# A change to a kernel

A Trainium2 kernel in raw Bass. Each change is traced through the code before it is run; then its result is given, and at the end why.

## The inputs

The reference program's inputs, by name, type and shape:

~~~text
L0_attn_a_x: float32 [2, 1024, 256]
L0_attn_a_Wq: float32 [256, 256]
L0_attn_a_Wk: float32 [256, 64]
L0_attn_a_Wv: float32 [256, 64]
L0_attn_a_Wo: float32 [256, 256]
L0_attn_a_b_out: float32 [256]
L0_attn_b_W_in: float32 [768, 256]
L0_attn_b_b_in: float32 [768]
L0_attn_b_W_out: float32 [256, 256]
L0_attn_b_b_out: float32 [256]
L0_ffn_Wr: float32 [256, 4]
L0_ffn_br: float32 [4]
L0_ffn_Wg: float32 [4, 256, 1024]
L0_ffn_Wu: float32 [4, 256, 1024]
L0_ffn_Wd: float32 [4, 1024, 256]
L1_attn_a_Wq: float32 [256, 256]
L1_attn_a_bq: float32 [256]
L1_attn_a_Wk: float32 [256, 256]
L1_attn_a_bk: float32 [256]
L1_attn_a_Wv: float32 [256, 256]
L1_attn_a_bv: float32 [256]
L1_attn_a_Wo: float32 [256, 256]
L1_attn_a_bo: float32 [256]
L1_attn_b_Wq: float32 [256, 256]
L1_attn_b_bq: float32 [256]
L1_attn_b_Wk: float32 [64, 256]
L1_attn_b_bk: float32 [64]
L1_attn_b_Wv: float32 [64, 256]
L1_attn_b_bv: float32 [64]
L1_attn_b_Wo: float32 [256, 256]
L1_attn_b_bo: float32 [256]
L1_ffn_gate_w: float32 [256, 8]
L1_ffn_w_gate: float32 [8, 256, 176]
L1_ffn_w_up: float32 [8, 256, 176]
L1_ffn_w_down: float32 [8, 176, 256]
L1_ffn_sw_gate: float32 [256, 352]
L1_ffn_sw_up: float32 [256, 352]
L1_ffn_sw_down: float32 [352, 256]
~~~

## The kernel

This version passes the check below. Parts that the changes do not touch are left out, as marked.

~~~python
from contextlib import ExitStack
import concourse.bass as bass
from concourse import mybir
ALU = mybir.AluOpType
ACT = mybir.ActivationFunctionType
AX_X = mybir.AxisListType.X
F32 = mybir.dt.float32
BF16 = mybir.dt.bfloat16
U32 = mybir.dt.uint32
P = 128
D = 256
FT = D // P
NB, SEQ = 2, 1024
NTOK = NB * SEQ
NT = NTOK // P
BT = SEQ // P
NG = NT // 4
LN_EPS = 1e-5
L1_TILES = 2 * NT + 8 - 1
RING = 3
GQ = 4
QK_COLS = D + D // GQ
NEG = -1e30
# ... lines 24 to 44 stand in the diff
        self.x = self.sb("x_res", [P, NT, D], F32)
        self.yn = self.sb("y_norm", [P, NT, D], F32)
        self.yt = self.sb("y_t", [P, FT, NTOK], F32)
        self.cx_pad = self.sb("ctx", [P, NT * D + D], F32)
        self.cx = self.cx_pad[:, 0:NT * D]
        self.stats = self.sb("ln_stats", [P, NT, 6], F32)
        self.mv = self.sb("ln_mv", [P, NT, 2], F32)
        self.rstd = self.sb("ln_rstd", [P, NT], F32)
        self.vareps = self.sb("ln_vareps", [P, NT], F32)
        self.mhalf = self.sb("minus_half", [P, NT], F32)
        self.half = self.sb("plus_half", [P, NT], F32)
        self.identf = self.sb("identf", [P, P], F32)
        self.identb = self.sb("identb", [P, P], BF16)
        self.region = {"w": self.sb("region_w", [P, 24576], F32), "a": self.sb("region_a", [P, 11450], F32)}
        self.psum = ctx.enter_context(nc.psum_tensor("psum", [P, 8, 512], F32))
        self.bank = [self.psum[:, i, :] for i in range(8)]
        self.sorted = nc.dram_tensor("sorted_rows", [L1_TILES * P, D], F32, kind="Internal").ap()
        self.results = nc.dram_tensor("result_rows", [L1_TILES * P, D], F32, kind="Internal").ap()
        self.zeros_out = self.sem("zeros_out")
    def sb(self, name, shape, dt):
        return self.ctx.enter_context(self.nc.sbuf_tensor(name, shape, dt))
    def sem(self, name):
        return self.ctx.enter_context(self.nc.semaphore(name))
# ... lines 68 to 71 left out
class Carve:
    def __init__(self, region, at=0):
        self.region, self.at = region, at
    def take(self, free, dt=F32, parts=P):
        n = 1
        for f in free:
            n *= f
        words = n if dt == F32 else (n + 1) // 2
        v = self.region[0:parts, self.at:self.at + words]
        self.at += words
        assert self.at <= self.region.shape[1], self.at
        if dt != F32:
            v = v.bitcast(dt)
        if len(free) == 2:
            v = v.rearrange("p (a b) -> p a b", a=free[0])
        if len(free) == 3:
            v = v.rearrange("p (a b c) -> p a b c", a=free[0], b=free[1])
        return v
# ... lines 90 to 92 left out
class Counted:
    def __init__(self, sem, base):
        self.sem, self.base = sem, base
    def at(self, n):
        return n + self.base if self.base else n
class Stage:
    def count(self, c, kind, **totals):
        counted = []
        for name, total in totals.items():
            key = f"{kind}_{name}"
            sem, base = c.counted.get(key) or (c.sem(key), 0)
            counted.append(Counted(sem, base))
# ... lines 105 to 113 left out
class Start(Stage):
    def __init__(self, c, x, identf, identb):
        self.c, self.x_dram, self.identf, self.identb = c, x, identf, identb
        self.x_in = [c.sem(f"x_in{g}") for g in range(NG)]
        self.const_in = c.sem("const_in")
        self.consts = c.sem("consts_set")
        self.zeros = c.cx_pad[:, NT * D:NT * D + D]
    def sync(self, sp):
# ... lines 122 to 125 left out
        sp.dma_start(c.identf[:, :], self.identf).then_inc(self.const_in, 16)
# ... lines 127 to 142 left out
class LayerNorm(Stage):
    def __init__(self, c, k, before):
        self.c, self.k, self.before = c, k, before
        self.stat = c.shared_sem("ln_stat")
        self.aggr = c.shared_sem("ln_aggr")
        self.veps = c.shared_sem("ln_veps")
        self.rstd = c.shared_sem("ln_rstd")
        self.norm = c.shared_sem("ln_norm")
        self.turned = c.shared_sem("ln_turned")
        self.yt0 = c.shared_sem("ln_yt0")
        self.yt1 = c.shared_sem("ln_yt1")
# ... lines 154 to 158 left out
    def vector(self, dve):
# ... lines 160 to 166 left out
        def normalize(g):
            dve.wait_ge(self.rstd, NG * k + g + 1)
            for t in range(4 * g, 4 * g + 4):
                dve.tensor_scalar(c.yn[:, t, :], c.x[:, t, :], c.mv[:, t, 0:1], c.rstd[:, t:t + 1],
                                  ALU.subtract, ALU.mult).then_inc(self.norm, 1)
# ... lines 172 to 206 left out
    def scalar(self, act):
        c, k = self.c, self.k
        for g in range(NG):
            act.wait_ge(self.turned, FT * (NG * k + g) + 1)
            act.activation(c.yt[:, 0, 512 * g:512 * g + 512], c.bank[4 + 2 * (g % 2)][:, :],
                           ACT.Copy).then_inc(self.yt0, 1)
class Project(Stage):
    def __init__(self, c, k, source, w, before):
        self.c, self.k, self.source, self.w, self.before = c, k, source, w, before
        self.turned = c.shared_sem("project_turned")
        self.ot0 = c.shared_sem("project_ot0")
        self.ot1 = c.shared_sem("project_ot1")
        self.prod = c.shared_sem("project_prod")
        self.added = c.shared_sem("project_added")
# ... lines 221 to 247 left out
    def scalar(self, act):
        c, k = self.c, self.k
        for g in range(NG):
            act.wait_ge(self.turned, FT * (NG * k + g) + 1)
            act.activation(c.yt[:, 0, 512 * g:512 * g + 512], c.bank[4 + 2 * (g % 2)][:, :],
                           ACT.Copy).then_inc(self.ot0, 1)
# ... lines 254 to 270 left out
        eng.wait_ge(self.added, NT * self.k + 4 * g + 4)
class Attention(Stage):
    def __init__(self, c, name, ln, hd, w, wo, tables, bias, bias_out, mask_q, identb, side_loads, late_loads):
        self.c, self.ln, self.hd = c, ln, hd
        self.nkv = D // GQ // hd
        self.units = NB * self.nkv
# ... lines 277 to 282 stand in the diff
        self.max_at = 64 if self.srows <= 64 else 0
        self.copies = (0, 64) if self.max_at else (0,)
        assert self.srows <= P
        nc = c.nc
        self.q_dram = nc.dram_tensor(name + "_q", [3, NB * D, SEQ], BF16, kind="Internal").ap()
        self.k_dram = nc.dram_tensor(name + "_k", [3, NB * D // GQ, SEQ], BF16, kind="Internal").ap()
        r = Carve(c.region["a"])
        self.wo = r.take([FT, D])
        self.v = r.take([self.units, BT, hd])
# ... lines 292 to 295 left out
        self.kp = [r.take([SEQ], BF16) for _ in range(SLOTS)]
        self.vp = [r.take([BT, 32]) for _ in range(SLOTS)]
        self.mparts = [r.take([4, P], BF16) for _ in range(2)]
        self.mneg = [r.take([4, GQ]) for _ in range(2)]
        self.mrest = [r.take([4, GQ]) for _ in range(2)]
        self.mrows = [r.take([512], BF16) for _ in range(2)]
        self.rden = [r.take([4, GQ]) for _ in range(2)]
        yn, yt = Carve(c.yn.rearrange("p t d -> p (t d)")), Carve(c.yt[:, 0, :])
        self.qp_words = [at.take([GQ * SEQ // 2]) for at in (yn, yn, yt)]
        self.qp = [words.bitcast(BF16).rearrange("p (h t) -> p h t", h=GQ) for words in self.qp_words]
        both = r.at
        self.w = r.take([FT, 3 * P])
        self.cos = r.take([BT, hd])
        self.sin = r.take([BT, hd])
        self.bias = r.take([3 * P])
        cx = Carve(c.cx)
        self.rot = [cx.take([QK_COLS]) for _ in range(2)]
        self.rotb = [cx.take([QK_COLS]) for _ in range(2)]
        self.qk = [cx.take([QK_COLS]) for _ in range(4)]
# ... lines 315 to 324 stand in the diff
         self.pads, self.vp_in, self.ring, self.ring_done, self.m_neg, self.m_in0, self.m_in1,
         self.st, self.exp, self.masked, self.pv, self.acc_out, self.den, self.biased) = \
            self.count(c, "attn", w_in=64, wo_in=16 * (5 if self.max_at else 3),
            q_in=16 * len(self.terms) * len(self.copies) * u, k_in=48 * len(self.copies) * u, prod=NT, rotm=3 * NT if hd == 8 else NT + 1,
            qk_done=NT, v_done=NT, turned=3 * NG, part1=3 * NG, rest_done=3 * NG, part2=3 * NG, part3=3 * NG,
            parts_out0=16 * NG, parts_out1=16 * NG, parts_out2=16 * NG, pads=2 + self.slot_pads * SLOTS, vp_in=u, ring=RING_UNIT * u,
            ring_done=RING_UNIT * u, m_neg=8 * u, m_in0=16 * u, m_in1=16 * u,
            st=len(STEPS) * u, exp=len(STEPS) * u, masked=BT * u, pv=len(COLS) * u, acc_out=2 * u, den=2 * u,
# ... lines 333 to 341 left out
    def every_unit(self, eng, unit, ahead=1):
        unit(0, 0, left=self.units - 1)
        rounds = (self.units - 1 - ahead) // SLOTS
        with eng.Fori(0, rounds) as k:
            for i in range(1, SLOTS + 1):
                unit(k * SLOTS + i, i % SLOTS, left=ahead)
        for u in range(1 + rounds * SLOTS, self.units):
            unit(u, u % SLOTS, left=self.units - 1 - u)
# ... lines 350 to 373 stand in the diff
        return 2 * (self.ring_turn_max(u if isinstance(u, int) else 2, half) % 2)
    def turn_out_bank(self, u, half):
        return 2 * (self.ring_turn_out(u if isinstance(u, int) else 2, half) % 2)
    def in_ring(self, eng, item):
        eng.wait_ge(self.ring.sem, self.ring.at(item + 1))
    def out_of_ring(self, eng, item):
        eng.wait_ge(self.ring_done.sem, self.ring_done.at(item + 1))
    def sync(self, sp):
        d, hd = self.dram, self.hd
        for dst, src in ((self.w, d["w"].rearrange("(f p) n -> p f n", p=P)),
# ... lines 384 to 386 left out
            sp.dma_start(dst, src).then_inc(self.w_in.sem, 16)
        for dst, src in ((self.wo, d["wo"].rearrange("(f p) n -> p f n", p=P)),
                         (self.bias_out, d["bias_out"].partition_broadcast(P)),
                         (self.mq, d["mq"])):
            sp.dma_start(dst, src).then_inc(self.wo_in.sem, 16)
        if self.max_at:
            sp.dma_start(self.mq_low[64:P], d["mq"][0:64, :]).then_inc(self.wo_in.sem, 16)
            sp.dma_start(self.ident_low[64:P], d["identb"][0:64, :]).then_inc(self.wo_in.sem, 16)
        def load(u, slot):
# ... lines 396 to 406 left out
        def load_max(u, half, slot):
            self.out_of_ring(sp, self.ring_turn_max(u, half))
            sp.dma_start(self.qp[slot][self.krows:self.srows, :, 512 * half:512 * half + 512],
                         self.mrows[half][0:3 * GQ, :]).then_inc(self.m_in[half].sem, 16)
        for n in range(3 * NG):
# ... lines 412 to 414 left out
            if f < FT:
                dst = self.q_dram[:, b * D + P * f:b * D + P * f + P, at:at + 512]
            else:
                dst = self.k_dram[:, b * rows:b * rows + rows, at:at + 512]
# ... lines 419 to 432 left out
        sp.wait_ge(self.pads.sem, self.pads.at(2 + self.slot_pads * SLOTS))
# ... lines 434 to 443 left out
        if self.late_loads:
            sp.wait_ge(self.pv.sem, self.pv.at(self.units * len(COLS)))
        for late in self.late_loads:
            late(sp)
    def gpsimd(self, pool):
        c, hd = self.c, self.hd
        self.ln.ready(pool, NG - 1)
        pads = [(parts, 0.0) for parts in self.mparts]
        for slot in range(SLOTS):
# ... lines 453 to 465 left out
        pool.wait_ge(self.wo_in.sem, self.wo_in.at(16 * (5 if self.max_at else 3)))
# ... lines 467 to 470 left out
        def copy_v(u, slot):
            pool.tensor_copy(self.vp[slot][:, :, 0:hd],
                             v_flat[:, bass.ds(u * (BT * hd), BT * hd)].rearrange("p (b d) -> p b d", d=hd))\
                .then_inc(self.vp_in.sem, 1)
        def split_max(u, half):
            neg, rest = self.mneg[half], self.mrest[half]
            part = [self.mparts[half][:, :, GQ * i:GQ * i + GQ] for i in range(3)]
            done = u * 8 + 4 * half
            self.out_of_ring(pool, self.ring_max(u, len(MAX_STEPS) - 1 if half else 7))
            if not (isinstance(u, int) and u == 0):
                self.in_ring(pool, self.ring_turn_max(u - 1, half))
            pool.nop(nofuse=True)
            pool.tensor_copy(part[0], neg).then_inc(self.m_neg.sem, 1)
            pool.wait_ge(self.m_neg.sem, self.m_neg.at(done + 1))
            pool.tensor_tensor(rest, neg, part[0], ALU.subtract).then_inc(self.m_neg.sem, 1)
            pool.wait_ge(self.m_neg.sem, self.m_neg.at(done + 2))
            pool.nop(nofuse=True)
            pool.tensor_copy(part[1], rest).then_inc(self.m_neg.sem, 1)
            pool.wait_ge(self.m_neg.sem, self.m_neg.at(done + 3))
            pool.tensor_tensor(part[2], rest, part[1], ALU.subtract).then_inc(self.m_neg.sem, 1)
            pool.wait_ge(self.m_neg.sem, self.m_neg.at(done + 4))
        def unit(u, slot, left):
            first = isinstance(u, int) and u == 0
            for s, (i, j, col) in enumerate(STEPS):
                if i == j:
                    p = self.p[col % P_RING][:, :, i % 4, :]
                    pool.wait_ge(self.exp.sem, self.exp.at(u * len(STEPS) + (s + 1)))
                    pool.nop(nofuse=True)
                    pool.affine_select(p, p, pattern=[[0, GQ], [1, P]],
                                       channel_multiplier=-1, base=0, compare_op=ALU.is_ge, fill=0.0)\
# ... lines 501 to 507 stand in the diff
                    split_max(u + 1, 0)
            if left:
                split_max(u + 1, 1)
        pool.wait_ge(self.v_done.sem, self.v_done.at(NT))
        pool.wait_ge(self.pads.sem, self.pads.at(2 + self.slot_pads * SLOTS))
# ... lines 513 to 515 left out
    def vector(self, dve):
        c, hd = self.c, self.hd
        heads = QK_COLS // hd
        by_head = lambda z: z.rearrange("p (n d) -> p n d", d=hd)
        dve.wait_ge(self.w_in.sem, self.w_in.at(64))
        if hd != 8:
            dve.tensor_tensor(self.cos, self.cos, self.sin, ALU.add).then_inc(self.rotm.sem, 1)
        def rotate(t):
            bt = t % BT
# ... lines 525 to 529 left out
            v = self.v[:, (t // BT) * self.nkv:(t // BT + 1) * self.nkv, bt, :]
# ... lines 531 to 563 left out
        for g in range(NG + 1):
            if g < NG:
                for t in range(4 * g, 4 * g + 4):
                    rotate(t)
            if g:
                for i in range(4):
                    if i < 3:
# ... lines 571 to 590 stand in the diff
                dve.wait_ge(self.m_in[half].sem, self.m_in[half].at(u * 16))
            dve.tensor_copy(self.mrows[half][0:3 * GQ, :],
                            c.bank[self.turn_max_bank(u, half)][0:3 * GQ, 0:256].bitcast(BF16))\
                .then_inc(self.ring_done.sem, 1)
        def normalize(u, half):
            z = c.bank[self.turn_out_bank(u, half)].rearrange("p (i h e) -> p i h e", i=4, e=32)
            at = u * (GQ * hd) + (u // self.nkv) * (BT * D - D) + 4 * half * D
            dst = c.cx_pad[:, bass.ds(at, 4 * D)].rearrange("p (i n) -> p i n", i=4)[:, :, 0:GQ * hd]
            self.in_ring(dve, self.ring_turn_out(u, half))
            dve.reciprocal(self.rden[half], z[:, :, :, hd]).then_inc(self.den.sem, 1)
            dve.wait_ge(self.den.sem, self.den.at(u * 2 + half + 1))
# ... lines 602 to 629 stand in the diff
    def scalar(self, act):
        c = self.c
        def first(n):
            rows = P if n % 3 < FT else QK_COLS - D
            act.wait_ge(self.turned.sem, self.turned.at(n + 1))
            if n >= 3:
                act.wait_ge(self.parts_out[n % 3].sem, self.parts_out[n % 3].at(16 * (n // 3)))
            act.activation(self.parts[n % 3][0:rows, 0, :], c.bank[4 + n % 4][0:rows, :], ACT.Copy)\
                .then_inc(self.part1.sem, 1)
        def second(n):
            rows = P if n % 3 < FT else QK_COLS - D
            act.wait_ge(self.rest_done.sem, self.rest_done.at(n + 1))
            act.activation(self.parts[n % 3][0:rows, 1, :], self.rest[n % 2][0:rows], ACT.Copy)\
                .then_inc(self.part2.sem, 1)
        for g in range(NG):
            for i in range(4):
                if i < 3:
                    first(3 * g + i)
                if i:
                    second(3 * g + i - 1)
# ... lines 650 to 658 stand in the diff
                act.wait_ge(self.st.sem, self.st.at(u * len(STEPS) + s + 1))
                if not (first and col < P_RING):
                    act.wait_ge(self.pv.sem, self.pv.at(u * len(COLS) + (col + 1 - P_RING)))
# ... lines 662 to 670 stand in the diff
    def tensor(self, pe):
        c, hd = self.c, self.hd
        pe.wait_ge(self.w_in.sem, self.w_in.at(64))
        def turn(g):
            pe.wait_ge(self.qk_done.sem, self.qk_done.at(4 * g + 4))
            self.ln.ready(pe, NG - 1)
            for f in range(3):
# ... lines 678 to 681 left out
                for q in range(4):
                    mm = pe.transpose(c.bank[4 + n % 4][0:rows, P * q:P * q + P],
                                      self.qk[q][:, P * f:P * f + rows], c.identf[:, :])
                mm.then_inc(self.turned.sem, 1)
        for g in range(NG):
            self.ln.ready(pe, g)
            for t in range(4 * g, 4 * g + 4):
                if t >= 4:
                    pe.wait_ge(self.rotm.sem, self.rotm.at(3 * (t - 3) if hd == 8 else t - 2))
# ... lines 691 to 699 left out
        pe.wait_ge(self.rotm.sem, self.rotm.at(3 * NT if hd == 8 else NT + 1))
        pe.wait_ge(self.wo_in.sem, self.wo_in.at(16 * (5 if self.max_at else 3)))
        def max_scores(u, k, slot):
# ... lines 703 to 710 left out
            for b in range(2):
                bank = c.bank[self.ring_bank(u, k) + b]
                head = h + b if half == 0 else h
                q = qp[lo_row:hi_row, head, P * i:P * i + P]
                lo = 512 * b * half
                n = min(512, (i + 1) * P - lo)
                diag = half == 0 or b == 1
                mm = pe.matmul(bank[:, 0:n], q, kp[lo_row:hi_row, lo:lo + n], start=True, stop=not diag,
                               skip_group_check=True)
                if diag and self.max_at:
# ... lines 721 to 728 left out
        def turn_max(u, half):
            pe.wait_ge(self.m_neg.sem, self.m_neg.at(u * 8 + (4 * half + 4)))
            self.out_of_ring(pe, self.ring_turn_max(u, half) - 2)
            for i in range(4):
                mm = pe.transpose(c.bank[self.turn_max_bank(u, half)].bitcast(BF16)[:, P * i:P * i + P],
                                  self.mparts[half][:, i, :], c.identb[:, :])
            mm.then_inc(self.ring.sem, 1)
        def turn_out(u, half):
            pe.wait_ge(self.acc_out.sem, self.acc_out.at(u * 2 + half + 1))
# ... lines 738 to 744 stand in the diff
            if s == 0 or s == 10:
                rows_in = self.m_in[0 if s == 0 else 1]
                pe.wait_ge(rows_in.sem, rows_in.at((u + 1) * 16))
            if not (first and s < 3):
                pe.wait_ge(self.exp.sem, self.exp.at(u * len(STEPS) + (s - 2)))
            bank = c.bank[ST_BANKS[s % 3]]
            mm = pe.matmul(bank[:, :], self.kp[slot][0:self.srows, P * j:P * j + P],
# ... lines 752 to 797 stand in the diff
        for k in range(8, 12):
# ... lines 799 to 805 stand in the diff
    def finished(self, pe, g):
        if g == 0:
            self.out_of_ring(pe, RING_UNIT * self.units - 1)
class Routing(Stage):
    def __init__(self, c, kind, ln, experts, top, w, bias, const, carve, **more):
# ... lines 811 to 813 left out
        assert experts * (NT + 1) <= 512 and self.tiles <= L1_TILES
        r, e = carve, experts
        late = Carve(c.region["a"], c.region["a"].shape[1] - 2 * top * NT)
        self.weight = [late.take([NT]) for _ in range(top)]
        self.placei = [late.take([NT]).bitcast(U32) for _ in range(top)]
        self.w = r.take([FT, e])
        self.b = r.take([e])
        self.order = r.take([e])
        t = lambda: r.take([NT, e])
        self.z, self.pr, self.left, self.eq, self.place = t(), t(), t(), t(), t()
        self.hit = [t() for _ in range(top)]
# ... lines 825 to 847 left out
    def sync(self, sp):
# ... lines 849 to 852 left out
        for dst, src in ((self.lower, q["lower"]), (self.ones, q["ones"]),
                         (self.edges, q["edges"].partition_broadcast(P)),
                         (self.numbers, q["numbers"][0:self.tiles].partition_broadcast(P))):
            sp.dma_start(dst, src).then_inc(self.const_in.sem, 16)
    def w_loaded(self, eng):
        eng.wait_ge(self.w_in.sem, self.w_in.at(32 if self.dram_b is not None else 16))
    def gpsimd(self, pool):
        for e in range(self.e):
            pool.memset(self.order[:, e:e + 1], float(self.e - e)).then_inc(self.orders.sem, 1)
# ... lines 862 to 874 left out
    def scalar(self, act):
        act.wait_ge(self.prod.sem, self.prod.at(1))
        act.activation(self.logits, self.c.bank[2][:, :], ACT.Copy).then_inc(self.logits_set.sem, 1)
        act.wait_ge(self.shifted.sem, self.shifted.at(1))
        act.activation(self.pr, self.z, ACT.Exp).then_inc(self.exp.sem, 1)
# ... lines 880 to 883 left out
    def choose(self, dve):
# ... lines 885 to 897 left out
        dve.wait_ge(self.exp.sem, self.exp.at(1))
# ... lines 899 to 902 left out
        left = self.pr
        for k in range(self.top):
# ... lines 905 to 910 left out
            if k + 1 < self.top:
# ... lines 912 to 914 left out
                left = self.left
# ... lines 916 to 920 left out
        e, before = self.e, self.c.bank[3]
# ... lines 922 to 931 left out
    def find_places(self, dve):
        e = self.e
        then = self.then
        before = self.c.bank[3][:, 0:e * (NT + 1)].rearrange("p (t e) -> p t e", e=e)
# ... lines 936 to 945 left out
        for k in range(self.top):
            then(dve, dve.tensor_tensor(self.eq, self.place, self.hit[k], ALU.mult))
            then(dve, dve.tensor_reduce(self.placef, self.eq, AX_X, ALU.add))
            dve.tensor_copy(self.placei[k], self.placef).then_inc(self.places.sem, 1)
            if k + 1 < self.top:
                dve.wait_ge(self.places.sem, self.places.at(k + 1))
# ... lines 952 to 955 left out
    def scatter(self, pool):
        c = self.c
        pool.wait_ge(self.places.sem, self.places.at(self.top))
# ... lines 959 to 985 left out
class Routed(Routing):
    def __init__(self, c, ln, experts, weights, w, bias, const, carve):
        tiles = NT + experts - 1
        super().__init__(
            c, "routed", ln, experts, 1, w, bias, const, carve, y_in=16 * tiles, y_turned=tiles, y_set=tiles,
            gprod=2 * tiles, uprod=2 * tiles, silu=2 * tiles, h_done=2 * tiles, h_turned=2 * tiles, ht0=tiles,
            ht1=tiles, down=tiles, o_set=tiles, o_out=16 * tiles, gathered0=64, gathered1=64, gathered2=64,
            gathered3=64, added=NT)
        (self.y_in, self.y_turned, self.y_set, self.gprod, self.uprod, self.silu, self.h_done, self.h_turned,
         self.ht0, self.ht1, self.down, self.o_set, self.o_out, *gathered, added) = self.more
        self.gathered, self.added, self.back = gathered, [added], [c.yn]
        self.weights, self.hidden = weights, weights.hidden // experts
        self.wg, self.wu = weights.wg, weights.wu
        self.wd = weights.wd.rearrange("p j d -> p (j d)")
        assert self.hidden == 1024
        r = carve
        self.y = r.take([D])
        self.yt = r.take([FT, P])
        self.g = r.take([self.hidden])
        self.h = r.take([self.hidden])
        self.ht = r.take([self.hidden // P, P])
        self.o = r.take([D])
# ... lines 1008 to 1036 left out
    def tensor(self, pe):
# ... lines 1038 to 1064 left out
        def down(k, first):
# ... lines 1066 to 1070 left out
            last = self.hidden // P - 1
# ... lines 1072 to 1089 left out
    def scalar(self, act):
        super().scalar(act)
        c = self.c
        def out(k, first):
# ... lines 1094 to 1096 left out
            act.activation(self.o, c.bank[7][:, 0:D], ACT.Copy).then_inc(self.o_set.sem, 1)
# ... lines 1098 to 1134 left out
class TopTwo(Routing):
    def __init__(self, c, ln, experts, weights, w, const, carve):
# ... lines 1137 to 1153 left out
        take = lambda free: [r.take(free) for _ in range(RING)]
# ... lines 1155 to 1198 left out
    def region_free(self, eng):
        for slot in self.o_out:
            eng.wait_ge(slot.sem, slot.at(16 * (self.tiles // RING)))
    def shared_steps(self, groups, up, down):
        m = self.weights.shared_tiles
        lo, hi = groups[0] * m, groups[-1] * m + m
# ... lines 1205 to 1282 left out
    def scalar(self, act):
# ... lines 1284 to 1294 left out
        def out(i, j, k):
# ... lines 1296 to 1298 left out
            act.activation(self.o[j], self.o_bank, ACT.Copy).then_inc(self.o_set.sem, 1)
# ... lines 1300 to 1354 left out
class KeyedSum(Stage):
    def __init__(self, c, name, ln, w, bias, cos, sin, wo, bias_out):
        self.c, self.ln = c, ln
        self.dram = (w, bias, cos, sin, wo, bias_out)
        r = Carve(c.region["a"])
        self.w = r.take([FT, 3 * D])
        self.bias = r.take([3 * D])
        self.cos = r.take([BT, P])
        self.sin = r.take([BT, P])
        self.wo = r.take([FT, D])
        self.bias_out = r.take([D])
        self.k = r.take([NT, D])
        self.ta = [r.take([2, P]) for _ in range(2)]
        self.tb = [r.take([2, P]) for _ in range(2)]
        self.ws = [r.take([FT, D]) for _ in range(NB)]
        self.ones = r.take([1])
        self.ss = r.take([NT])
        self.norm = r.take([NT])
        self.rnorm = r.take([NT])
        (self.w_in, self.prod, self.lin, self.v_done, self.cosm, self.sinm, self.rot, self.square, self.root,
         self.floor, self.rec, self.kv, self.sums, self.scaled, self.xy, self.biased, self.one) = (
            c.sem(f"{name}_{n}") for n in
            "w_in prod lin v_done cosm sinm rot square root floor rec kv sums scaled xy biased one".split())
    def sync(self, sp):
        w, bias, cos, sin, wo, bias_out = self.dram
        for dst, src in ((self.w, w.rearrange("(f p) n -> p f n", p=P)), (self.bias, bias.partition_broadcast(P)),
# ... lines 1381 to 1384 left out
            sp.dma_start(dst, src).then_inc(self.w_in, 16)
    def gpsimd(self, pool):
# ... lines 1387 to 1394 left out
        def root(b):
            s = slice(b * BT, b * BT + BT)
            pool.wait_ge(self.square, (b + 1) * BT)
# ... lines 1398 to 1409 left out
    def tensor(self, pe):
# ... lines 1411 to 1424 left out
        for b in range(NB):
            pe.wait_ge(self.kv, (b + 1) * BT)
# ... lines 1427 to 1440 left out
    def vector(self, dve):
# ... lines 1442 to 1454 left out
        for t in range(NT):
# ... lines 1456 to 1474 left out
            if t == BT + 1:
                dve.wait_ge(self.v_done, BT)
# ... lines 1477 to 1493 left out
class LinearAttention(Stage):
    HEAD = 16
    EPS = 1e-6
    def __init__(self, c, name, ln, wq, wkv, bq, bkv, wo, bo, decay, block, member, at):
        self.c, self.ln = c, ln
        self.dram = (wq, wkv, bq, bkv, wo, bo, decay, block, member)
        r = Carve(c.region["a"])
        self.wq = r.take([FT, D])
        self.wkv = r.take([FT, 2 * D])
        self.wo = r.take([FT, D])
        self.bq = r.take([FT])
        self.bkv = r.take([2 * D])
        self.bo = r.take([D])
        self.decay = r.take([BT])
        self.block = r.take([P])
        self.member = r.take([P // self.HEAD])
        self.kt = [r.take([D]) for _ in range(2)]
        self.nh = P // self.HEAD
        self.bd = [r.take([FT, P + self.nh]) for _ in range(NB)]
        self.den = [r.take([FT, self.nh]) for _ in range(2)]
        self.rden = [r.take([FT, self.nh]) for _ in range(2)]
        self.k = r.take([NT, D])
        r = Carve(c.region["w"], at)
        self.v = r.take([NT, FT, P + 1])
        self.qt = r.take([FT, NTOK])
        (self.w_in, self.qprod, self.q_done, self.kvprod, self.k_lin, self.v_done, self.k_done, self.one,
         self.sums, self.bd_done, self.outp, self.dn, self.rc, self.rd, self.o_done, self.biased) = (
            c.sem(f"{name}_{n}") for n in
            "w_in qprod q_done kvprod k_lin v_done k_done one sums bd_done outp dn rc rd o_done biased".split())
    def sync(self, sp):
        wq, wkv, bq, bkv, wo, bo, decay, block, member = self.dram
        for dst, src in ((self.wq, wq.rearrange("(f p) n -> p f n", p=P)),
# ... lines 1526 to 1529 left out
            sp.dma_start(dst, src).then_inc(self.w_in, 16)
# ... lines 1531 to 1538 left out
    def tensor(self, pe):
# ... lines 1540 to 1559 left out
        for b in range(NB):
            pe.wait_ge(self.k_done, (b + 1) * BT)
            pe.wait_ge(self.v_done, (b + 1) * BT)
# ... lines 1563 to 1568 left out
        for t in range(NT):
            pe.wait_ge(self.bd_done, 2 * FT * (t // BT + 1))
# ... lines 1571 to 1625 left out
class Weights(Stage):
    def __init__(self, c, name, wg, wu, wd, hidden):
        self.c, self.hidden, self.dram = c, hidden, (wg, wu, wd)
        r = Carve(c.region["w"])
        self.nj = hidden // P
        self.wg, self.wu, self.wd = r.take([FT, hidden]), r.take([FT, hidden]), r.take([self.nj, D])
        self.end = r.at
        self.loaded = c.sem(name + "_loaded")
# ... lines 1634 to 1636 left out
    def loads(self):
        wg, wu, wd = self.dram
        return [lambda sp, dst=dst, src=src: sp.dma_start(dst, src).then_inc(self.loaded, 16)
# ... lines 1640 to 1644 left out
class SharedWeights(Stage):
    def __init__(self, c, name, wgu, wd, sg, su, sd):
        self.ln = None
        self.c, self.dram = c, (wgu, wd, sg, su, sd)
        self.experts, self.hidden, self.shared = wd.shape[0], wd.shape[1], sd.shape[0]
        self.shared_tiles = -(-self.shared // P)
        r = Carve(c.region["w"])
        self.wgu = r.take([FT, self.experts * 2 * self.hidden])
        self.wd0, self.wd1 = r.take([self.experts * D]), r.take([self.experts * D])
        self.sg, self.su, self.sd = r.take([FT, self.shared]), r.take([FT, self.shared]), r.take([self.shared_tiles, D])
        self.end = r.at
        self.loaded = c.sem(name + "_loaded")
        self.padded = c.sem(name + "_padded")
# ... lines 1658 to 1662 left out
    def sync(self, sp):
# ... lines 1664 to 1669 left out
        for dst, src in ((self.sg, sg.rearrange("(f p) n -> p f n", p=P)), (self.su, su.rearrange("(f p) n -> p f n", p=P)),
# ... lines 1671 to 1677 left out
            sp.dma_start(dst, src).then_inc(self.loaded, 16)
    def wait(self, eng):
        eng.wait_ge(self.loaded, 16 * 7)
class After(Stage):
    def __init__(self, stage):
        self.stage = stage
    def sync(self, sp):
        self.stage.region_free(sp)
class Finish(Stage):
    def __init__(self, c, out, before):
        self.c, self.out, self.before, self.out_done = c, out, before, c.sem("out_done")
# ... lines 1689 to 1700 left out
def build(nc, t, out):
    with ExitStack() as ctx:
# ... lines 1703 to 1707 left out
        last = [start]
# ... lines 1709 to 1721 left out
        def attention(name, hd, w, wo, tables, bias, bias_out, side_loads=(), late_loads=()):
# ... lines 1723 to 1767 left out
        def _(sp):
# ... lines 1769 to 1771 left out
        def _(pool):
# ... lines 1773 to 1775 left out
        def _(act):
# ... lines 1777 to 1779 left out
        def _(pe):
# ... lines 1781 to 1783 left out
        def _(dve):
# ... lines 1785 to 1851 left out
~~~

## The check

Each version is built for the chip and then run in the instruction-level simulator with its race detector on. The run must end, and the outputs must be finite and agree with the reference within bounds. A version can fail by a data race, a semaphore race, a deadlock, NaN or inf, wrong values, a read of memory that it has not written, or a refusal by the build. The simulator fills memory that was never written with NaN and refuses most reads of bytes that still belong to an earlier tile.

## Change 1, to the kernel above

~~~diff
--- before.py
+++ after.py
@@ -24,21 +24,36 @@
 COLS = [(half, j) for half in range(2) for j in range(4 * half + 4)]
 STEPS = [(i, j, c) for c, (half, j) in enumerate(COLS) for i in range(max(j, 4 * half), 4 * half + 4)]
 LAST_STEP = [max(s for s, step in enumerate(STEPS) if step[2] == c) for c in range(len(COLS))]
-GROUPS = [(0,), (1,), (2, 3), (4,), (5,), (6,), (7,), (8,), (9,), (10, 11)]
 MAX_STEPS = [(0, i, h) for i in range(4) for h in (0, 2)] + [(1, i, h) for i in range(4, 8) for h in range(GQ)]
 SLOTS = 3
 ST_BANKS, ACC_BANK = (4, 5, 7), 6
-LAG = 3
 P_RING = 4
 P_AT = 16384
-VALUES_AT = {(LAST_STEP[g[-1]] + LAG) % len(STEPS): g for g in GROUPS}
 RING_UNIT = len(MAX_STEPS) + 4
-RING_MAX = [k + (k > 2) + (k > 4) + (k > 11) + (k > 13) for k in range(len(MAX_STEPS))]
-TURN_MAX1_AT, TURN_OUT1_AT, TURN_OUT0_AT, TURN_MAX0_AT = 3, 7, 17, 20
-MAX_AT = [0, 0, 1, 4, 5, 8, 10, 11, 12, 13, 14, 15, 18, 19, 21, 22, 23, 25, 26, 27, 29, 30, 31, 33]
-FIRST_TURN_MAX1_AT = 6
-FIRST_OWN_AT = [s for s in range(6) for _ in range(2)]
-FIRST_MAX_AT = [7, 7, 8, 8, 9, 9, 10, 11, 12, 13, 14, 15, 18, 19, 21, 22, 23, 25, 26, 27, 29, 30, 31, 33]
+class Order:
+    def __init__(self, max_at, turn_max1, turn_out1, turn_out0, turn_max0, values_at, acc_out1, acc_out0, own_at=()):
+        self.max_at, self.own_at = max_at, own_at
+        self.turn_max1, self.turn_out1, self.turn_out0, self.turn_max0 = turn_max1, turn_out1, turn_out0, turn_max0
+        self.values_at, self.acc_out1, self.acc_out0 = values_at, acc_out1, acc_out0
+    def maxima(self, s):
+        return [k for k, at in enumerate(self.max_at) if at == s]
+    def own_maxima(self, s):
+        return [k for k, at in enumerate(self.own_at, len(MAX_STEPS) - len(self.own_at)) if at == s]
+    def values(self, s):
+        return [(at // len(STEPS), col) for col, at in enumerate(self.values_at) if at % len(STEPS) == s]
+VALUES_8 = [8, 11, 14, 15, 18, 25, 28, 30, 34, 35, 36, 38]
+VALUES_16 = [9, 10, 11, 16, 18, 23, 27, 29, 33, 35, 36, 37]
+ORDERS = {
+    8: (Order([5, 7, 8, 8, 8, 8, 9, 10, 12, 14, 15, 15, 17, 18, 20, 24, 25, 26, 27, 29, 30, 31, 33, 35],
+              5, None, 22, 19, VALUES_8, 2, 15, [0, 1, 1, 1, 1, 1, 1, 1, 2, 5, 5, 5]),
+        Order([0, 1, 1, 3, 4, 7, 8, 9, 10, 13, 14, 15, 16, 18, 19, 20, 23, 25, 26, 28, 29, 31, 33, 35],
+              2, 5, 22, 30, VALUES_8, 2, 15)),
+    16: (Order([7, 9, 9, 9, 9, 10, 10, 11, 12, 13, 16, 17, 18, 22, 23, 24, 26, 27, 28, 29, 30, 31, 34, 35],
+               7, None, 19, 20, VALUES_16, 6, 15, [0, 0, 0, 0, 1, 1, 2, 4, 5, 6, 7, 7]),
+         Order([0, 1, 1, 3, 4, 5, 7, 9, 10, 10, 11, 12, 13, 17, 17, 19, 23, 26, 27, 28, 28, 31, 33, 34],
+               2, 20, 24, 15, VALUES_16, 6, 15)),
+}
+SPLIT_AT = {8: 7, 16: 9}
 class Core:
     def __init__(self, nc, ctx):
         self.nc, self.ctx, self.shared, self.counted = nc, ctx, {}, {}
@@ -277,6 +292,7 @@
         self.scale = float(hd) ** -0.5
         self.side_loads, self.late_loads = side_loads, late_loads
         self.dram = dict(w=w, wo=wo, tables=tables, bias=bias, bias_out=bias_out, mq=mask_q, identb=identb)
+        self.first_order, self.order = ORDERS[hd]
         self.terms = [(a, b) for a in range(3) for b in range(3) if a + b <= 2]
         self.krows = len(self.terms) * hd
         self.srows = self.krows + 3
@@ -315,10 +331,11 @@
         self.rest = [cx.take([512]) for _ in range(2)]
         self.parts = [r.take([3, 512], BF16) for _ in range(3)]
         r = Carve(c.region["a"], both)
-        self.acc = r.take([512])
+        self.acc = [r.take([512]) for _ in range(2)]
         r = Carve(c.region["w"], P_AT)
         self.p = [r.take([GQ, 4, P]) for _ in range(P_RING)]
         u = self.units
+        self.ring_at = self.ring_places()
         self.slot_pads = 3 if self.max_at else 5
         (self.w_in, self.wo_in, self.q_in, self.k_in, self.prod, self.rotm, self.qk_done, self.v_done,
          self.turned, self.part1, self.rest_done, self.part2, self.part3, self.parts_out0, self.parts_out1, self.parts_out2,
@@ -350,24 +367,37 @@
     def each_unit(self, unit):
         for u in range(self.units):
             unit(u, u % SLOTS, left=self.units - 1 - u)
+    def ring_places(self):
+        places = [("max", 0, k) for k in range(8)] + [("turn_max", 0, 0)] + [("max", 0, k) for k in range(8, 12)]
+        for u in range(self.units):
+            order, last = self.order if u else self.first_order, u == self.units - 1
+            for s in range(len(STEPS)):
+                places += [("max", u, k) for k in order.own_maxima(s)]
+                if s == order.turn_max1 and u == 0:
+                    places.append(("turn_max", u, 1))
+                if not last:
+                    places += [("max", u + 1, k) for k in order.maxima(s)]
+                if s == order.turn_max1 and u:
+                    places.append(("turn_max", u, 1))
+                if s == order.turn_out1:
+                    places.append(("turn_out", u - 1, 1))
+                if s == order.turn_out0:
+                    places.append(("turn_out", u, 0))
+                if s == order.turn_max0 and not last:
+                    places.append(("turn_max", u + 1, 0))
+        places.append(("turn_out", self.units - 1, 1))
+        assert len(places) == RING_UNIT * self.units
+        return {item: n for n, item in enumerate(places)}
+    def ring_place(self, what, u, k):
+        if isinstance(u, int):
+            return self.ring_at[what, u, k]
+        return u * RING_UNIT + (self.ring_at[what, 2, k] - 2 * RING_UNIT)
     def ring_max(self, u, k):
-        if isinstance(u, int) and u == 0:
-            return k if k < 8 else k + 1
-        if isinstance(u, int) and u == 1 and k < 5:
-            return 26 + k
-        return u * RING_UNIT + (RING_MAX[k] - 4)
+        return self.ring_place("max", u, k)
     def ring_turn_max(self, u, half):
-        if isinstance(u, int) and u == 0:
-            return 25 if half else 8
-        if half == 0:
-            return u * RING_UNIT + 13
-        return u * RING_UNIT + (24 if isinstance(u, int) and u == self.units - 1 else 27)
+        return self.ring_place("turn_max", u, half)
     def ring_turn_out(self, u, half):
-        if half == 0:
-            return u * RING_UNIT + (26 if isinstance(u, int) and u == self.units - 1 else 38)
-        if isinstance(u, int) and u >= self.units - 2:
-            return u * RING_UNIT + (27 if u == self.units - 1 else RING_UNIT + 25)
-        return u * RING_UNIT + (RING_UNIT + 30)
+        return self.ring_place("turn_out", u, half)
     def ring_bank(self, u, k):
         return 2 * (self.ring_max(u if isinstance(u, int) else 2, k) % 2)
     def turn_max_bank(self, u, half):
@@ -501,7 +531,7 @@
                         .then_inc(self.masked.sem, 1)
                 if s == 0 and first:
                     split_max(0, 1)
-                if s == 9 and left:
+                if s == SPLIT_AT[hd] and left:
                     if not first:
                         pool.wait_ge(self.pv.sem, self.pv.at(u * len(COLS) - (len(COLS) - 1)))
                     copy_v(u + 1, (slot + 1) % SLOTS)
@@ -571,20 +601,19 @@
                         cut_first(3 * (g - 1) + i)
                     if i:
                         cut_second(3 * (g - 1) + i - 1)
-        def maxima(u, k0, k1):
-            for k in range(k0, k1):
-                half, i, h = MAX_STEPS[k]
-                n = (i + 1) * P
-                bank = self.ring_bank(u, k)
-                both = c.psum[:, bank:bank + 2, :]
-                if half == 0:
-                    src, dst = both[:, :, 0:n], self.mneg[0][:, i, h:h + 2]
-                else:
-                    src, dst = both.rearrange("p a b -> p (a b)")[:, 0:n], self.mneg[1][:, i - 4, h:h + 1]
-                self.in_ring(dve, self.ring_max(u, k))
-                if k in (0, 8) and not (isinstance(u, int) and u == 0):
-                    dve.wait_ge(self.m_neg.sem, self.m_neg.at(u * 8 - (4 if k == 0 else 0)))
-                dve.tensor_reduce(dst, src, AX_X, ALU.max, negate=True).then_inc(self.ring_done.sem, 1)
+        def maximum(u, k):
+            half, i, h = MAX_STEPS[k]
+            n = (i + 1) * P
+            bank = self.ring_bank(u, k)
+            both = c.psum[:, bank:bank + 2, :]
+            if half == 0:
+                src, dst = both[:, :, 0:n], self.mneg[0][:, i, h:h + 2]
+            else:
+                src, dst = both.rearrange("p a b -> p (a b)")[:, 0:n], self.mneg[1][:, i - 4, h:h + 1]
+            self.in_ring(dve, self.ring_max(u, k))
+            if k in (0, 8) and not (isinstance(u, int) and u == 0):
+                dve.wait_ge(self.m_neg.sem, self.m_neg.at(u * 8 - (4 if k == 0 else 0)))
+            dve.tensor_reduce(dst, src, AX_X, ALU.max, negate=True).then_inc(self.ring_done.sem, 1)
         def rows_out(u, half):
             self.in_ring(dve, self.ring_turn_max(u, half))
             if not (isinstance(u, int) and u == 0):
@@ -602,28 +631,28 @@
             dve.tensor_tensor(dst.rearrange("p i (h d) -> p i h d", d=hd), z[:, :, :, 0:hd],
                               over(self.rden[half], 3, hd), ALU.mult).then_inc(self.ring_done.sem, 1)
         def unit(u, slot, left):
-            first = isinstance(u, int) and u == 0
-            if first:
-                maxima(0, 12, len(MAX_STEPS))
-                rows_out(0, 1)
-                maxima(1, 0, 5)
-            else:
+            order = self.order if u else self.first_order
+            for s in range(len(STEPS)):
+                for k in order.own_maxima(s):
+                    maximum(u, k)
+                if s == order.turn_max1 and u == 0:
+                    rows_out(u, 1)
                 if left:
-                    maxima(u + 1, 0, 3)
-                rows_out(u, 1)
-                if left:
-                    maxima(u + 1, 3, 5)
-                normalize(u - 1, 1)
-            if left:
-                maxima(u + 1, 5, 12)
-            normalize(u, 0)
-            if left:
-                maxima(u + 1, 12, 14)
-                rows_out(u + 1, 0)
-                maxima(u + 1, 14, len(MAX_STEPS))
-        maxima(0, 0, 8)
+                    for k in order.maxima(s):
+                        maximum(u + 1, k)
+                if s == order.turn_max1 and u:
+                    rows_out(u, 1)
+                if s == order.turn_out1:
+                    normalize(u - 1, 1)
+                if s == order.turn_out0:
+                    normalize(u, 0)
+                if s == order.turn_max0 and left:
+                    rows_out(u + 1, 0)
+        for k in range(8):
+            maximum(0, k)
         rows_out(0, 0)
-        maxima(0, 8, 12)
+        for k in range(8, 12):
+            maximum(0, k)
         self.each_unit(unit)
         normalize(self.units - 1, 1)
         dve.wait_ge(self.biased.sem, self.biased.at(NT))
@@ -650,9 +679,9 @@
         self.all_parts_out(act)
         def acc_out(u, half):
             act.wait_ge(self.pv.sem, self.pv.at(u * len(COLS) + (len(COLS) if half else 4)))
-            if not (isinstance(u, int) and u == 0 and half == 0):
-                self.in_ring(act, self.ring_turn_out(u, 0) if half else self.ring_turn_out(u - 1, 1))
-            act.activation(self.acc, c.bank[ACC_BANK][:, :], ACT.Copy).then_inc(self.acc_out.sem, 1)
+            if u:
+                self.in_ring(act, self.ring_turn_out(u - 1, half))
+            act.activation(self.acc[half], c.bank[ACC_BANK][:, :], ACT.Copy).then_inc(self.acc_out.sem, 1)
         def unit(u, slot, left):
             first = isinstance(u, int) and u == 0
             for s, (i, j, col) in enumerate(STEPS):
@@ -662,9 +691,9 @@
                 act.activation(self.p[col % P_RING][:, :, i % 4, :],
                                c.bank[ST_BANKS[s % 3]].rearrange("p (h t) -> p h t", h=GQ), ACT.Exp,
                                scale=self.scale).then_inc(self.exp.sem, 1)
-                if s == LAG - 1 and not first:
+                if s == self.order.acc_out1 and not first:
                     acc_out(u - 1, 1)
-                if s == 9 + LAG:
+                if s == self.order.acc_out0:
                     acc_out(u, 0)
         self.each_unit(unit)
         acc_out(self.units - 1, 1)
@@ -738,7 +767,7 @@
             self.out_of_ring(pe, self.ring_turn_out(u, half) - 2)
             for i in range(4):
                 mm = pe.transpose(c.bank[self.turn_out_bank(u, half)][:, P * i:P * i + P],
-                                  self.acc[:, P * i:P * i + P], c.identf[:, :])
+                                  self.acc[half][:, P * i:P * i + P], c.identf[:, :])
             mm.then_inc(self.ring.sem, 1)
         def scores(u, s, slot, first):
             i, j, col = STEPS[s]
@@ -752,46 +781,45 @@
                            self.qp[slot][0:self.srows, :, P * i:P * i + P],
                            start=True, stop=True)
             mm.then_inc(self.st.sem, 1)
-        def values(u, group, slot, first):
-            for col in group:
-                half, j = COLS[col]
-                if col == 0:
-                    pe.wait_ge(self.vp_in.sem, self.vp_in.at(u + 1))
-                if col == 4 or (col == 0 and not first):
-                    pe.wait_ge(self.acc_out.sem, self.acc_out.at(u * 2 + (1 if col else 0)))
-                pe.wait_ge(self.exp.sem, self.exp.at(u * len(STEPS) + (LAST_STEP[col] + 1)))
-                if j >= 4 * half:
-                    pe.wait_ge(self.masked.sem, self.masked.at(u * BT + (j + 1)))
-                lo = max(j - 4 * half, 0)
-                for h in range(GQ):
-                    mm = pe.matmul(c.bank[ACC_BANK][32 * h:32 * h + 32, P * lo:512], self.vp[slot][:, j, :],
-                                   self.p[col % P_RING][:, h, lo:4, :], start=(j == 0), stop=(j == 4 * half + 3))
-                mm.then_inc(self.pv.sem, 1)
+        def values(u, col, slot, first):
+            half, j = COLS[col]
+            if col == 0:
+                pe.wait_ge(self.vp_in.sem, self.vp_in.at(u + 1))
+            if col == 4 or (col == 0 and not first):
+                pe.wait_ge(self.acc_out.sem, self.acc_out.at(u * 2 + (1 if col else 0)))
+            pe.wait_ge(self.exp.sem, self.exp.at(u * len(STEPS) + (LAST_STEP[col] + 1)))
+            if j >= 4 * half:
+                pe.wait_ge(self.masked.sem, self.masked.at(u * BT + (j + 1)))
+            lo = max(j - 4 * half, 0)
+            for h in range(GQ):
+                mm = pe.matmul(c.bank[ACC_BANK][32 * h:32 * h + 32, P * lo:512], self.vp[slot][:, j, :],
+                               self.p[col % P_RING][:, h, lo:4, :], start=(j == 0), stop=(j == 4 * half + 3))
+            mm.then_inc(self.pv.sem, 1)
         def unit(u, slot, left):
-            first = isinstance(u, int) and u == 0
+            first = u == 0
+            order = self.first_order if first else self.order
             for s in range(len(STEPS)):
                 scores(u, s, slot, first)
-                if first:
-                    for k in range(12, len(MAX_STEPS)):
-                        if FIRST_OWN_AT[k - 12] == s:
-                            max_scores(0, k, 0)
+                for k in order.own_maxima(s):
+                    max_scores(u, k, slot)
+                if s == order.turn_max1 and first:
+                    turn_max(u, 1)
                 if left:
-                    for k in range(len(MAX_STEPS)):
-                        if (FIRST_MAX_AT if first else MAX_AT)[k] == s:
-                            max_scores(u + 1, k, (slot + 1) % SLOTS)
-                if s == (FIRST_TURN_MAX1_AT if first else TURN_MAX1_AT):
+                    for k in order.maxima(s):
+                        max_scores(u + 1, k, (slot + 1) % SLOTS)
+                if s == order.turn_max1 and not first:
                     turn_max(u, 1)
-                if s == TURN_OUT1_AT and not first:
+                if s == order.turn_out1:
                     turn_out(u - 1, 1)
-                if s == TURN_OUT0_AT:
+                if s == order.turn_out0:
                     turn_out(u, 0)
-                if s == TURN_MAX0_AT and left:
+                if s == order.turn_max0 and left:
                     turn_max(u + 1, 0)
-                if s in VALUES_AT:
-                    if s >= LAG:
-                        values(u, VALUES_AT[s], slot, first)
+                for late, col in order.values(s):
+                    if not late:
+                        values(u, col, slot, first)
                     elif not first:
-                        values(u - 1, VALUES_AT[s], (slot - 1) % SLOTS, False)
+                        values(u - 1, col, (slot - 1) % SLOTS, False)
         for k in range(8):
             max_scores(0, k, 0)
         turn_max(0, 0)
@@ -799,7 +827,9 @@
             max_scores(0, k, 0)
         pe.wait_ge(self.rest_done.sem, self.rest_done.at(3 * NG))
         self.each_unit(unit)
-        values(self.units - 1, GROUPS[-1], (self.units - 1) % SLOTS, False)
+        for col, at in enumerate(self.order.values_at):
+            if at >= len(STEPS):
+                values(self.units - 1, col, (self.units - 1) % SLOTS, False)
         turn_out(self.units - 1, 1)
     def source(self, t, f):
         return self.c.cx[:, D * t + P * f:D * t + P * f + P]
~~~

### Trace

1. Hunks in order.
 - Constants: GROUPS, LAG, VALUES_AT, RING_MAX and the position lists give way to class `Order`, `ORDERS` for hd 8 and 16, and `SPLIT_AT`.
 - Attention init: `first_order`, `order`; `acc` becomes two 512-word buffers in region a; `ring_at` is computed.
 - `ring_places` and `ring_place` replace the closed formulas of `ring_max`, `ring_turn_max`, `ring_turn_out` (semaphores ring and ring_done, banks 0-3).
 - Pool: the split moves to s=7 (hd 8) or stays at 9 (hd 16).
 - Vector: `maximum` per item, unit loop per step.
 - Scalar: `acc_out` writes `acc[half]`, with new waits and positions.
 - Tensor: `turn_out` reads `acc[half]`; `values` takes one column; unit loop and tail follow the orders.

2. Steps. The column sizes are 4,3,2,1,4,4,4,4,4,3,2,1, so there are 36 steps and LAST_STEP = 3,6,8,9,13,17,21,25,29,32,34,35. RING_UNIT is 8+16+4 = 28. Every `values_at` exceeds its LAST_STEP: hd 8 has 8,11,14,15,18,25,28,30,34,35,36,38; hd 16 has 9,10,11,16,18,23,27,29,33,35,36,37.

3. Do ring positions match issue order? `ring_places` emits own maxima, turn_max1 for unit 0, the next unit's maxima, turn_max1 for later units, turn_out1, turn_out0, turn_max0. The PE loop and the DVE loop have the same seven clauses in that order. Unit 0 ends at 13+12+1+24+2 = 52; each middle unit adds 28; the last adds 3, then 1. The total is 28U, as the assert demands. Bank parity uses the true position for integer u, and PE and DVE both run `each_unit` with integers. The ring agrees on both sides, and `finished` waits for its last item.

4. Register u: `ring_place` extrapolates from unit 2. Which items are irregular? For hd 8, unit 0 places turn_max(0,1)=25, max(1,0)=26, turn_max(1,0)=40, turn_out(0,0)=42. Unit 1 begins at 52: k0-2 at 52-54, turn_max(1,1)=55, turn_out(0,1)=58, k7=61, turn_out(1,0)=70, turn_max(2,0)=76. The formula gives turn_max(1,0) as 48, not 40. For hd 16 the truth is again 40, while turn_max(2,0)=66 makes the formula 38, two short.

5. Does that hurt the pool, if it loops with a register? With u=1, `split_max(2, 0)` waits `in_ring(ring_turn_max(1,0))`, which is 48 or 38. But the line before it waits `out_of_ring(self.ring_max(u, ... 7))`, item 61 (hd 8) or 60 (hd 16). DVE finishes item 60 only after item 40 was transposed and read, so mparts[0] is free. The wrong number is covered. Half 1 is 55 by both routes.

6. SP's `load_max(u, half)` waits `out_of_ring(ring_turn_max(u, half))` alone. With a register u=1, half=0, hd 16, it would wait for 39 increments and could read `mrows[0]` before item 40. The calls are in lines 434 to 443, left out. If load_max(u+1,0) is called from unit u, unit 0 is an integer and the register starts at 2, which is exact. This cannot be settled from the print and stays the residual risk.

7. p ring against `values_at`, hd 8. exp of column 4 (s=10) needs pv of column 0, issued at s=8; column 5 (s=14) needs 11; column 6 (18) needs 14; 7 (22) needs 15; 8 (26) needs 18; 9 (30) needs 25; 10 (33) needs 28; 11 (35) needs 30. The next unit's columns 0,1,2,3 (s=0,4,7,9) need 34, 35, s=0 and s=2. For hd 16 the same needs at s=10,14,18,22,26,30,33,35 meet 9,10,11,16,18,23,27,29, then 33, 35, s=0, s=1. No exp waits on a PE instruction behind scores that need that exp.

8. Could acc_out block? hd 8: ACT after exp 15 waits for pv column 3, which PE issues at s=15. hd 16: PE issues it at s=16, and scores(16) needs only 14 exps of the unit. Column 4 at s=18 waits acc_out; scores(18) needs exp 15, completed before acc_out. acc_out1 follows exp 2 (hd 8), with column 11 issued at s=2, or exp 6 (hd 16), with column 11 at s=1. Column 0 then waits `acc_out.at(2u)` at s=8 or 9. That order is live.

9. Is each `acc[half]` reused safely? `if u: self.in_ring(act, self.ring_turn_out(u - 1, half))` waits for the transposes that read the same half. hd 16 turns half 1 at s=20 and copies the next one in the following unit, at s=6. The acc_out count order (u-1,1), (u,0) fits `u*2+half+1`. The den counts follow turn_out1 5<22 and 20<24, so that order holds too.

10. Space and aliasing of `acc[1]`: from `both`, w takes 768 words, cos and sin 8·hd each, bias 384, then parts 3·768. So 1024 words stay inside the former extent, over w, cos, sin and, for hd 8, 128 bias words. Of those, w, cos and sin are read by PE projections and DVE rotations. ACT reaches acc only after `st`, which PE issues after `rest_done.at(3 * NG)`; rest_done depends on `turned`, which depends on `qk_done` of every group. The bias words are q columns, which hd 8 never reads. No overlap in time.

11. Pool split at s=7 (hd 8). In unit 0 it blocks until max(1,7), PE s=10. Before that, PE needs masks of column 0 only (s=8); column 2's mask (s=7) precedes the split, and column 3's (s=9) is needed at 15. hd 16: k7 at s=11 at the latest; column 3's mask precedes the split. `copy_v` waits pv 12u-11, beyond unit u-2's last use of the slot. Fine.

12. turn_max1 at s=5 or 7 in unit 0 follows the last own maximum; `split_max(0, 1)` runs after mask s=0 and waits item 24. It precedes scores(10), which needs m_in1. Later units turn at s=2 after max 23 at s=35 or 34 of the previous unit. DVE's k=0 and k=8 waits on m_neg (8u-4, 8u) name splits already able to run. turn_max0 at 30, 15, 19, 20 follows k7 at 9, 9, 10, 11. No cycle appears.

13. Operands: acc slices are fp32 SBUF as before; the PSUM reads are unchanged in form. The Trainium skill's PSUM page requires guarding by bank and quadrant between engines; the `ring - 2` waits on turns and the acc_out wait do that for banks 0-3 and 6. The wait in max_scores lies in lines left out.

14. Weighing: no printed line fails. The riskiest new access is ACT's write of `acc[1]`, closed by the in_ring wait on the same half and by rest_done. The open doubt is the hd 16 register extrapolation of turn_max(1,0) in SP's unseen loop. The forecast is a pass, with a race as the alternative.

Verdict before the run: it passes the check (chance of passing: 80 in 100).

### Result

The version passed the check. It also gave the right result on a Trainium2 chip.

## Why change 1 passed

A near version deadlocked:

~~~text
DeadlockException: Deadlock detected!
simulate(): machine quiescent with 18 timeline(s) still parked — deadlock:
  core 0 I-15207: parked on SemWait { wait: SyncWait { sync_type: semaphore, id: 145, ant_name: Some("attn_acc_out"), wait_mode: sem_ge_imm, wait_value: Some(35), wait_reg: None }, receive_overhead_ns: 12 }
  core 0 I-20954: parked on SemWait { wait: SyncWait { sync_type: semaphore, id: 136, ant_name: Some("attn_ring"), wait_mode: sem_ge_imm, wait_value: Some(518), wait_reg: None }, receive_overhead_ns: 7 }
[cut]
~~~

From that version to this one:

~~~diff
--- before.py
+++ after.py
@@ -25,5 +25,4 @@
 STEPS = [(i, j, c) for c, (half, j) in enumerate(COLS) for i in range(max(j, 4 * half), 4 * half + 4)]
 LAST_STEP = [max(s for s, step in enumerate(STEPS) if step[2] == c) for c in range(len(COLS))]
-GROUPS = [(0,), (1,), (2, 3), (4,), (5,), (6,), (7,), (8,), (9,), (10, 11)]
 MAX_STEPS = [(0, i, h) for i in range(4) for h in (0, 2)] + [(1, i, h) for i in range(4, 8) for h in range(GQ)]
 SLOTS = 3
@@ -333,5 +332,5 @@
         self.parts = [r.take([3, 512], BF16) for _ in range(3)]
         r = Carve(c.region["a"], both)
-        self.acc = r.take([512])
+        self.acc = [r.take([512]) for _ in range(2)]
         r = Carve(c.region["w"], P_AT)
         self.p = [r.take([GQ, 4, P]) for _ in range(P_RING)]
@@ -681,7 +680,7 @@
         def acc_out(u, half):
             act.wait_ge(self.pv.sem, self.pv.at(u * len(COLS) + (len(COLS) if half else 4)))
-            if not (isinstance(u, int) and u == 0 and half == 0):
-                self.in_ring(act, self.ring_turn_out(u, 0) if half else self.ring_turn_out(u - 1, 1))
-            act.activation(self.acc, c.bank[ACC_BANK][:, :], ACT.Copy).then_inc(self.acc_out.sem, 1)
+            if u:
+                self.in_ring(act, self.ring_turn_out(u - 1, half))
+            act.activation(self.acc[half], c.bank[ACC_BANK][:, :], ACT.Copy).then_inc(self.acc_out.sem, 1)
         def unit(u, slot, left):
             first = isinstance(u, int) and u == 0
@@ -769,5 +768,5 @@
             for i in range(4):
                 mm = pe.transpose(c.bank[self.turn_out_bank(u, half)][:, P * i:P * i + P],
-                                  self.acc[:, P * i:P * i + P], c.identf[:, :])
+                                  self.acc[half][:, P * i:P * i + P], c.identf[:, :])
             mm.then_inc(self.ring.sem, 1)
         def scores(u, s, slot, first):
~~~

The place most open to failure is the hd 16 order, with `turn_out1` at 20, `acc_out0` at 15 and column 4 at 18. In the near version, with one `acc`, `acc_out(u, 0)` had to wait for `self.ring_turn_out(u - 1, 1)`, because that transpose read the same buffer. PE issues it only at s=20. At s=18 `values` for column 4 waits `acc_out.at(u * 2 + 1)`. ACT waits for PE's s=20 while PE waits for ACT.

The message fits. Taking the hd 8 stage as first (16 units, likely), the bases are acc_out 32 and ring 448. PE's wait 35 is 32+3, so u=1, column 4. Ring 518 is 448+70, item 69, which is `max` k=15 of unit 2 at s=19. DVE is likely the engine parked there, starved behind PE. ACT's own wait would be 519 (item 70) and is not in the printed part.

Now `self.acc = [r.take([512]) for _ in range(2)]` and `self.in_ring(act, self.ring_turn_out(u - 1, half))` make half 0 wait for the previous unit's s=24 turn (s=19 in unit 0), already passed. The old kernel's `TURN_OUT1_AT` of 7 preceded its half-0 copy at 9 + LAG = 12. The rule comes from the code and the message.

The trace in hindsight. The forecast was right. Steps 8 and 9 decided it, but neither joined them: step 8 called the order live from the `pv` and `acc_out` waits without testing ACT's `in_ring` wait, and step 9 used that wait for reuse safety only. The dependence of half 0 on `turn_out1` at s=20, past column 4 at s=18, was never named.

Steps 4 to 6 rest partly on left-out lines: whether Pool and SP loop with a register is not printed. The pass shows that the doubt about `turn_max(1, 0)` caused no reported failure; it does not show which form the loop has. Step 13 left the `max_scores` wait unseen.

To carry over. When a schedule moves a buffer's drain later than the copy that refills the same buffer, follow the refill's wait to its issue step and check that the issuing engine does not first wait on that refill. Do so for each order table, since here only the hd 16 steady order closes the cycle.
